# A change to a kernel

A Trainium2 kernel in raw Bass. Each change is traced through the code before it is run; then its result is given, and at the end why.

## The inputs

From the reference program:

~~~python
kernel_name = 'mk_seq_postln_d1_jaxref_r4_c9e7ab'
_drawn_inputs = setup_inputs
def setup_inputs(seed: int=0):
    np.random.seed(seed)
    _w = jnp.asarray
    def _L0_attn_setup():
        import jax, jax.numpy as jnp
        import numpy as np
        B, T, D_MODEL, D_STATE = (8, 512, 256, 64)
        key = jax.random.key(seed)
        ks = jax.random.split(key, 11)
        def lecun(k, shape):
            fan_in = shape[0]
            return jax.random.normal(k, shape, jnp.float32) / jnp.sqrt(jnp.float32(fan_in))
        return {'x': jax.random.normal(ks[0], (B, T, D_MODEL), jnp.float32), 'W_in': lecun(ks[1], (D_MODEL, D_STATE)), 'b_in': jnp.zeros((D_STATE,), jnp.float32), 'W_gate': lecun(ks[2], (D_MODEL, D_MODEL)), 'b_gate': jnp.zeros((D_MODEL,), jnp.float32), 'A': lecun(ks[3], (D_STATE, D_STATE)), 'Bm': lecun(ks[4], (D_STATE, D_STATE)), 'C': lecun(ks[5], (D_MODEL, D_STATE)), 'D': lecun(ks[6], (D_MODEL, D_STATE)), 'W_out': lecun(ks[7], (D_MODEL, D_MODEL)), 'b_out': jnp.zeros((D_MODEL,), jnp.float32)}
    _L0_attn_in = _L0_attn_setup()
    def _L0_ffn_setup():
        import jax, jax.numpy as jnp
        import numpy as np
        def _binarize(w):
            alpha = jax.lax.stop_gradient(jnp.mean(jnp.abs(w), axis=1, keepdims=True))
            bw = alpha * jnp.sign(w)
            return w + jax.lax.stop_gradient(bw - w)
        key = jax.random.key(seed)
        k1, k2, k3, k4, k5 = jax.random.split(key, 5)
        D, H = (256, 1024)
        x = jax.random.normal(k1, (64, 196, D), dtype=jnp.float32)
        w1 = jax.random.normal(k2, (H, D), dtype=jnp.float32) * 0.02
        b1 = jax.random.normal(k3, (H,), dtype=jnp.float32) * 0.02
        w2 = jax.random.normal(k4, (D, H), dtype=jnp.float32) * 0.02
        b2 = jax.random.normal(k5, (D,), dtype=jnp.float32) * 0.02
        return {'x': x, 'w1': w1, 'b1': b1, 'w2': w2, 'b2': b2}
    _L0_ffn_in = _L0_ffn_setup()
    _d = {'L0_attn_x': _L0_attn_in['x'], 'L0_attn_W_in': _L0_attn_in['W_in'], 'L0_attn_b_in': _L0_attn_in['b_in'], 'L0_attn_W_gate': _L0_attn_in['W_gate'], 'L0_attn_b_gate': _L0_attn_in['b_gate'], 'L0_attn_A': _L0_attn_in['A'], 'L0_attn_Bm': _L0_attn_in['Bm'], 'L0_attn_C': _L0_attn_in['C'], 'L0_attn_D': _L0_attn_in['D'], 'L0_attn_W_out': _L0_attn_in['W_out'], 'L0_attn_b_out': _L0_attn_in['b_out'], 'L0_ffn_w1': _L0_ffn_in['w1'], 'L0_ffn_b1': _L0_ffn_in['b1'], 'L0_ffn_w2': _L0_ffn_in['w2'], 'L0_ffn_b2': _L0_ffn_in['b2']}
    _x0 = _d['L0_attn_x']
    _d['L0_attn_x'] = jax.random.normal(jax.random.fold_in(jax.random.key(seed), 1), (2, 4096, 256), dtype=_x0.dtype)
    del _x0
    return _d
def setup_inputs(seed=0):
    import zlib
    import numpy as np
    out = dict(_drawn_inputs(seed))
    spreads = {'L0_attn_b_in': (0.0, 0.52), 'L0_attn_b_gate': (0.0, 0.727), 'L0_attn_b_out': (0.0, 0.1)}
    factors = {'L0_ffn_b1': 8.0, 'L0_ffn_b2': 2.923}
    for name, (base, spread) in spreads.items():
        noise = np.random.default_rng([zlib.crc32(name.encode()), seed]).standard_normal(out[name].shape)
        drawn = base * np.exp(spread * noise) if base else spread * noise
        out[name] = jnp.asarray(drawn.astype(out[name].dtype))
    for name, factor in factors.items():
        out[name] = (out[name] * factor).astype(out[name].dtype)
    return out
~~~

## The kernel

This version passes the check below. Parts that the changes do not touch are left out, as marked.

~~~python
from contextlib import ExitStack
import concourse.bass as bass
from concourse import mybir
F32 = mybir.dt.float32
F16 = mybir.dt.float16
F32R = mybir.dt.float32r
I32 = mybir.dt.int32
ALU = mybir.AluOpType
ACT = mybir.ActivationFunctionType
AX = mybir.AxisListType
P = 128
STEPS = 4
RING = 3
WARM = 40
LN_EPS = 1e-5
GUESS_TOLERANCE = 2.0 ** -18
X_SCALE = 1024.0
TOP = 2.0 ** 14
EXPONENT_BITS = 0x7F800000
def gated_rnn_ffn(nc, x, W_in, b_in, W_gate, b_gate, A, Bm, C, D, W_out, b_out, w1, b1, w2, b2, out):
    BATCH, T, DM = x.shape
    NS = A.shape[0]
    H = w1.shape[0]
    KD = DM // P
    HC = H // P
    CHUNKS = P // BATCH
    L = T // CHUNKS
    NB = L // STEPS
    N = STEPS * P
    T0 = L - WARM
    B0 = T0 // STEPS
    PREP = 10
    WHOLE_U = 3
    BEFORE = 5
    IN_PARTS = NB - 2
    GATE_ORDER = (9, 12, 15, 2, 5, 0, 1, 6, 7, 8, 3, 4, 10, 11, 13, 14)
    FIRST_Y = (WARM + 11 * STEPS + 2, WARM + 12 * STEPS + 2)
    FIRST_OUT = WARM + L - 7
    assert NS == 64 and KD == 2 and L % STEPS == 0 and T0 % STEPS == 0 and N == 512 and HC == 8
    assert B0 % 2 == 0 and NB % 2 == 0 and sorted(GATE_ORDER) == list(range(NB))
    assert all(GATE_ORDER[p] == (B0 + WHOLE_U + RING * p) % NB for p in range(BEFORE))
    def turned_at(t):
        return divmod(t + 2 * STEPS, STEPS)
    def pieces_at(t):
        if t < WHOLE_U * STEPS or t in FIRST_Y or FIRST_OUT <= t < FIRST_OUT + STEPS:
            return 0
        return 1 if turned_at(t)[0] < NB + 1 and t < NB * STEPS - 7 else 2 if t < NB * STEPS - STEPS else 3
    def pieces_before(t):
        return sum(pieces_at(i) for i in range(t))
    def gate_half_done(g):
        return next((t for t in range(WARM + L) if pieces_before(t + 1) >= 6 * g + 6), WARM + L)
    x_rows = x.rearrange("b (c s) d -> (b c) s d", s=L)
    out_rows = out.rearrange("b (c s) d -> (b c) s d", s=L)
    with ExitStack() as ctx:
        def sb(name, shape, dt=F32):
            return ctx.enter_context(nc.sbuf_tensor(name, shape, dt))
        def sem(name):
            return ctx.enter_context(nc.semaphore(name))
        xT = sb("xT", [P, NB, KD, N])
        with nc.sbuf_tensor("gT_parts", [P, NB, KD, N], F32R) as gT_parts:
            pass
        gT = sb("gT", [P, NB, KD, N])
        hu = sb("hu", [P, L + 1, P])
        with nc.sbuf_tensor("w_in", [P, KD, P], F32) as w_in:
            pass
        cd_lo = sb("cd_lo", [P, DM], F32R)
        w_gate = sb("w_gate", [P, KD, DM])
        w_out_hi = sb("w_out_hi", [P, KD, DM], F32R)
        w_out_lo = sb("w_out_lo", [P, KD, DM], F32R)
        w_rec = sb("w_rec", [P, P])
        with nc.sbuf_tensor("w_pack", [P, KD, P], F32R) as w_pack:
            pass
        cd_hi = sb("cd_hi", [P, DM], F32R)
        w1s = sb("w1s", [P, HC, KD, P], F16)
        w2s = sb("w2s", [P, KD, HC, P], F16)
        b_in_col = sb("b_in_col", [P, 1])
        b_gate_col = sb("b_gate_col", [P, KD])
        b1_col = sb("b1_col", [P, HC])
        alpha1 = sb("alpha1", [P, HC])
        alpha2 = sb("alpha2", [P, KD])
        alpha2_row = sb("alpha2_row", [P, DM])
        half_b_out = sb("half_b_out", [P, DM])
        b2_row = sb("b2_row", [P, DM])
        ident = sb("ident", [P, P])
        small = sb("small", [P, 32])
        neg_half = sb("neg_half", [P, STEPS])
        neg_one = sb("neg_one", [P, STEPS])
        eps = sb("eps", [P, STEPS])
        flag_i = sb("flag_i", [1, 1], I32)
        with nc.sbuf_tensor("xg_hi", [P, 2, KD, N], F32R) as xg_hi, nc.sbuf_tensor("xg_lo", [P, 2, KD, N], F32R) as xg_lo:
            pass
        x_load = sb("x_load", [P, STEPS, DM])
        hu_hi = sb("hu_hi", [P, STEPS, P], F32R)
        hu_lo = sb("hu_lo", [P, STEPS, P], F32R)
        ys_hi = sb("ys_hi", [P, KD, N], F32R)
        ys_lo = sb("ys_lo", [P, KD, N], F32R)
        x1_rows = sb("x1_rows", [P, STEPS, DM])
        with nc.sbuf_tensor("w_gate_hi", [P, KD, DM], F32R) as w_gate_hi, \
                nc.sbuf_tensor("w_gate_lo", [P, KD, DM], F32R) as w_gate_lo:
            pass
        hid = sb("hid", [P, 3, 2, N], F16)
        stats = sb("stats", [P, 2, STEPS, 6])
        moments = sb("moments", [P, 2, STEPS, 2])
        rstd1 = sb("rstd1", [P, STEPS])
        rstd2 = sb("rstd2", [P, NB, STEPS])
        shift2 = sb("shift2", [P, NB, STEPS])
        bank = [ctx.enter_context(nc.psum_tensor(f"bank{i}", [P, N], F32)) for i in range(8)]
        s_win = sem("w_in_in")
        s_bin = sem("b_in_in")
        s_wrec = sem("recurrence_weights_in")
        s_wb = sem("gate_weights_in")
        s_wc = sem("late_weights_in")
        s_w12 = sem("ffn_weights_in")
        s_x0 = [sem(f"first_step_in{i}") for i in range(STEPS)]
        s_xin = [sem(f"x_block_in{i}") for i in range(RING)]
        s_const = sem("constants_ready")
        s_ident = sem("identity_steps")
        s_zero = sem("zero_tile_ready")
        s_h0 = sem("initial_state_ready")
        s_xt = sem("x_transposed")
        s_xtr = sem("xT_ready")
        s_umm = sem("u_product")
        s_u = sem("u_ready")
        s_scan = sem("scan_product")
        s_h = sem("state_ready")
        s_wgs = sem("w_gate_parts_ready")
        s_xgh = [sem(f"gate_x_hi_ready{i}") for i in range(2)]
        s_xgl = [sem(f"gate_x_parts_ready{i}") for i in range(2)]
        s_gmm = sem("gate_product")
        s_g = sem("gate_ready")
        s_cmp = sem("compare_steps")
        s_cnt = sem("mismatches_counted")
        s_flag = sem("flag_ready")
        s_rscan = sem("repair_product")
        s_rh = sem("repair_state")
        s_done = sem("states_final")
        s_prep = sem("prep_chain")
        s_sgn = sem("signs_ready")
        s_cdp = sem("cd_transposed")
        s_cd = sem("cd_ready")
        s_xph = sem("x_high_part_ready")
        s_xpl = sem("x_low_part_ready")
        s_wp = sem("w_in_parts_ready")
        s_uc = sem("u_rest_copied")
        s_wt = sem("sign_weights_turned")
        s_mt = sem("bound_transposed")
        s_m1 = sem("bound_reduced")
        s_mb = sem("bound_broadcast")
        s_a2p = sem("alpha2_broadcast")
        s_dg = sem("alpha2_diagonal")
        s_scale = sem("scales_ready")
        s_hb = sem("half_bias_ready")
        s_again = sem("products_after_repair")
        s_redo = sem("first_block_after_repair")
        s_huhi = sem("hu_hi_ready")
        s_hulo = sem("hu_lo_ready")
        s_ymm = sem("y_product")
        s_yd = sem("y_less_x_ready")
        s_t = sem("gated_y_ready")
        s_ys = sem("ys_ready")
        s_yhi = sem("ys_hi_ready")
        s_ylo = sem("ys_lo_ready")
        s_wsplit = sem("w_out_parts_ready")
        s_omm = sem("out_product")
        s_xl = sem("x_reloaded")
        s_xb = sem("x_plus_bias_ready")
        s_sum1 = sem("first_sum_ready")
        s_sp1 = sem("first_spread_ready")
        s_v1 = sem("first_moments_ready")
        s_e1 = sem("first_variance_with_eps")
        s_rs1 = sem("first_rstd_ready")
        s_sp2 = sem("second_spread_ready")
        s_v2 = sem("second_moments_ready")
        s_e2 = sem("second_norm_steps")
        s_rs2 = sem("second_scale_and_shift_ready")
        s_x1 = sem("x1_ready")
        s_x1t = sem("x1_transposed")
        s_xhi = sem("x1_hi_ready")
        s_xlo = sem("x1_lo_ready")
        s_x1c = sem("x1_rows_copied")
        s_xtd = sem("x1_parts_turned")
        s_x1b = sem("residual_ready")
        s_f1 = sem("hidden_product")
        s_gelu = sem("gelu_ready")
        s_hhi = sem("hidden_hi_ready")
        s_hlo = sem("hidden_lo_ready")
        s_f2 = sem("ffn_product")
        s_f2_first = sem("last_ffn_product_first_pair")
        s_scaled = sem("ffn_scaled")
        s_r2 = sem("ffn_residual_ready")
        s_or = sem("out_ready")
        s_or_pool = sem("out_ready_by_gpsimd")
        s_or_last = sem("last_out_ready")
        s_last_sum = sem("last_sum_ready")
        s_last_root = sem("last_roots")
        s_last_shift = sem("last_shift_ready")
        s_st = sem("out_stored")
        y0_hu_hi, y0_hu_lo = (gT_parts[:, 10, i].rearrange("p (s r) -> p s r", r=P) for i in range(2))
        y0_stage = gT[:, 11]
        y0_hi = gT_parts[:, 13]
        y0_lo = gT_parts[:, 14]
        redo_stage = x1_rows[:, :, :].rearrange("p s d -> p (s d)").rearrange("p (k n) -> p k n", k=KD)
        ident16 = hid[:, 2, 1, 0:P]
        zeros = hid[:, 0, 0, :]
        def xrow_buf(slot):
            return gT[:, 6 + slot].rearrange("p k n -> p (k n)").rearrange("p (s d) -> p s d", d=DM)
        def parts_of(o):
            place, other = divmod(o - WHOLE_U, RING)
            if other:
                return xg_hi[:, 1], xg_lo[:, 1]
            return (gT_parts[:, 0], gT_parts[:, 1]) if place % 2 else (xg_hi[:, 0], xg_lo[:, 0])
        u_rest = hid[:, 2, 0, :].bitcast(F32)
        def pair_of(which):
            return bank[which][:, :].rearrange("p (e d) -> p e d", d=DM)
        def rows_of(buf, n):
            return buf[:, n].rearrange("p k n -> p (k n)").rearrange("p (s d) -> p s d", d=DM)
# ... lines 217 to 240 left out
        HALVES = (slice(0, NS), slice(NS, P))
        PAIRS = ((0, 1), (2, 3))
        HIDDEN_BANKS = (3, 4, 5)
        TURNED = 2
        def beside(n, half):
            return hu[HALVES[half], bass.ds(n * STEPS + (1 - half), STEPS), :]
        def y_bank(n, m):
            return bank[2 + m if n < 2 else 2]
        def out_bank(n, pair):
            return bank[(4 if n == 0 else 6) + pair]
        def due(b):
            return 0 <= b < NB
# ... lines 253 to 275 left out
            def load_x(b):
                sp.wait_ge(s_sum1, b * 2)
                sp.dma_start(x_load[:, :, :], x_rows[:, b * STEPS:(b + 1) * STEPS, :]).then_inc(s_xl, 16)
            def turn(b, pair):
                sp.wait_ge(s_xlo, b * 2 + pair + 1)
                sp.dma_start(x1T[:, b, pair].rearrange("p h s k r -> p (h s k) r"),
                             x1_parts[:, b, pair].rearrange("p h c -> p (h c)"), transpose=True).then_inc(s_xtd, 16)
            def store(b):
                sp.wait_ge(s_or, b + 1)
                sp.dma_start(out_rows[:, b * STEPS:(b + 1) * STEPS, :], rows_of(gT, b)).then_inc(s_st, 16)
# ... lines 286 to 303 left out
        def _(pool):
# ... lines 305 to 328 left out
            pool.tensor_tensor(w_pack[:, :, 0:NS], w_in[:, :, NS:P], w_pack[:, :, NS:P].bitcast(F32),
                               ALU.subtract).then_inc(s_wp, 1)
            pool.wait_ge(s_wb, 32)
            pool.wait_ge(s_umm, 1)
            pool.tensor_copy(w_gate_hi[:, :, :], w_gate[:, :, :]).then_inc(s_wgs, 1)
            pool.wait_ge(s_wgs, 1)
            pool.tensor_tensor(w_gate_lo[:, :, :], w_gate[:, :, :], w_gate_hi[:, :, :].bitcast(F32),
                               ALU.subtract).then_inc(s_wgs, 1)
            for o in range(WHOLE_U, NB):
                high, low = parts_of(o)
                j = (B0 + o) % NB
                for half in range(2):
                    at = slice(half * (N // 2), (half + 1) * (N // 2))
                    pool.wait_ge(s_xph, (o - WHOLE_U) * 2 + half + 1)
                    pool.tensor_tensor(low[:, :, at], xT[:, j, :, at], high[:, :, at].bitcast(F32),
                                       ALU.subtract).then_inc(s_xpl, 1)
            def hu_low(b, half):
                pool.wait_ge(s_huhi, b * 2 + half + 1)
                high, low = (hu_hi, hu_lo) if b > 0 else (y0_hu_hi, y0_hu_lo)
                pool.tensor_tensor(low[HALVES[half], :, :], beside(b, half), high[HALVES[half], :, :].bitcast(F32),
                                   ALU.subtract).then_inc(s_hulo, 1)
                pool.wait_ge(s_hulo, b * 2 + half + 1)
            def mix(b, m):
                pool.wait_ge(s_t, b * KD + m + 1)
                pool.tensor_tensor(gT[:, b, m, :], gT[:, b, m, :], xT[:, b, m, :], ALU.add).then_inc(s_ys, 1)
            def ys_low(b, m):
                pool.wait_ge(s_yhi, b * KD + m + 1)
                whole, high, low = (gT[:, b], ys_hi, ys_lo) if b > 0 else (y0_stage, y0_hi, y0_lo)
                pool.tensor_tensor(low[:, m, :], whole[:, m, :], high[:, m, :].bitcast(F32),
                                   ALU.subtract).then_inc(s_ylo, 1)
            def add_bias(b):
                pool.wait_ge(s_xl, b * 16 + 16)
                pool.tensor_tensor(x_load[:, :, :], x_load[:, :, :],
                                   half_b_out[:, None, :].broadcast_to([P, STEPS, DM]), ALU.add).then_inc(s_xb, 1)
            def residual(b):
                if b < TURNED:
                    pool.wait_ge(s_x1, b * 2 + 2)
                else:
                    pool.wait_ge(s_x1c, (b - TURNED + 1) * 2)
                    pool.wait_ge(s_xtd, (b - TURNED + 1) * 32)
                pool.tensor_tensor(rows_of(gT, b), x1_rows[:, :, :],
                                   b2_row[:, None, :].broadcast_to([P, STEPS, DM]), ALU.add).then_inc(s_x1b, 1)
            def first_rstd(b, pair):
                tiles = slice(2 * pair, 2 * pair + 2)
                pool.wait_ge(s_v1, b * 2 + pair + 1)
                pool.tensor_tensor(rstd1[:, tiles], moments[:, 0, tiles, 1], eps[:, tiles], ALU.add).then_inc(s_e1, 1)
                pool.wait_ge(s_e1, b * 2 + pair + 1)
                pool.tensor_tensor(rstd1[:, tiles], rstd1[:, tiles], neg_half[:, tiles], ALU.pow).then_inc(s_rs1, 1)
            def second_rstd(b, tiles, moments_done, steps_done):
                pool.wait_ge(s_v2, moments_done)
                pool.tensor_tensor(rstd2[:, b, tiles], moments[:, 1, tiles, 1], eps[:, tiles], ALU.add)
                pool.tensor_tensor(shift2[:, b, tiles], moments[:, 1, tiles, 0], neg_one[:, tiles],
                                   ALU.mult).then_inc(s_e2, 1)
                pool.wait_ge(s_e2, steps_done + 1)
                pool.tensor_tensor(rstd2[:, b, tiles], rstd2[:, b, tiles], neg_half[:, tiles], ALU.pow).then_inc(s_e2, 1)
                pool.wait_ge(s_e2, steps_done + 2)
                pool.tensor_tensor(shift2[:, b, tiles], shift2[:, b, tiles], rstd2[:, b, tiles],
                                   ALU.mult).then_inc(s_rs2, 1)
            ALL_TILES = slice(0, STEPS)
# ... lines 388 to 409 left out
            def gate_x_low(place):
                pool.wait_ge(s_xgh[0], (place - BEFORE - 1) // 2 + 1)
                for k in range(KD):
                    pool.tensor_tensor(xg_lo[:, 0, k, :], xT[:, GATE_ORDER[place], k, :], xg_hi[:, 0, k, :].bitcast(F32),
                                       ALU.subtract).then_inc(s_xgl[0], 1)
            for place in (6, 8, 10):
                gate_x_low(place)
# ... lines 417 to 472 left out
        def _(act):
# ... lines 474 to 495 left out
            def u_copy(o, half):
                act.wait_ge(s_umm, o * 2 + half + 1)
                act.wait_ge(s_u, o * 2 + half)
                nc.scalar.activation(u_rest[NS:P, :], bank[4 + half][0:NS, 0:N // 2], ACT.Copy).then_inc(s_uc, 1)
            def sign_quarter(which, quarter):
                stage, sign = ((w1_stage, w1_sgn), (w2_stage, w2_sgn))[which]
                at = slice(quarter * 2, quarter * 2 + 2) if which == 0 else slice(None)
                cols = slice(None) if which == 0 else slice(quarter * (H // 4), (quarter + 1) * (H // 4))
                if quarter == 0:
                    act.wait_ge(s_w12, 32)
                done = nc.scalar.activation(sign[:, at, cols], stage[:, at, cols], ACT.Sign)
                if quarter == 3:
                    done.then_inc(s_sgn, 1)
            SIGN_STEPS = (28, 32, 34, 38, 40, 44, 46, 50)
# ... lines 510 to 540 left out
            def ys_high(b, m):
                act.wait_ge(s_ys, b * KD + m + 1)
                if m == 0 and b > 0:
                    act.wait_ge(s_omm, b * 2)
                nc.scalar.activation(ys_hi[:, m, :], gT[:, b, m, :], ACT.Copy).then_inc(s_yhi, 1)
            def x1_hi(b, pair):
                if b < TURNED:
                    act.wait_ge(s_x1t, b * 2 + pair + 1)
                    high = x1T[:, b, pair, 0].rearrange("p s k r -> p (s k r)")
                else:
                    act.wait_ge(s_x1, b * 2 + pair + 1)
                    high = x1_parts[:, b, pair, 0]
                nc.scalar.activation(high, bank[6 + pair][:, :], ACT.Copy, scale=X_SCALE).then_inc(s_xhi, 1)
            def x1_copy(b, pair):
                act.wait_ge(s_xlo, b * 2 + pair + 1)
                act.wait_ge(s_x1b, b)
                nc.scalar.activation(x1_rows[:, 2 * pair:2 * pair + 2, :], pair_of(6 + pair), ACT.Copy).then_inc(s_x1c, 1)
            def hu_high(b, half):
                if half == 0 and b > 1:
                    act.wait_ge(s_ymm, b * KD)
                elif half == 0:
                    act.wait_ge(s_gmm, IN_PARTS * KD)
                nc.scalar.activation(hu_hi[HALVES[half], :, :], beside(b, half), ACT.Copy).then_inc(s_huhi, 1)
            def hidden_gelu(b, c):
                which = HIDDEN_BANKS[c % 3]
                act.wait_ge(s_f1, b * HC + c + 1)
                nc.scalar.activation(bank[which][:, :], bank[which][:, :], ACT.Gelu, bias=b1_col[:, c:c + 1],
                                     scale=alpha1[:, c:c + 1]).then_inc(s_gelu, 1)
            def hidden_hi(b, c):
                act.wait_ge(s_gelu, b * HC + c + 1)
                if b > 0 or c >= 3:
                    act.wait_ge(s_f2, b * HC + c - 2 if c >= 3 else b * HC + (-1, 0, -2)[c])
                nc.scalar.activation(hid[:, c % 3, 0, :], bank[HIDDEN_BANKS[c % 3]][:, :], ACT.Copy,
                                     scale=hid_scale[:, 0:1]).then_inc(s_hhi, 1)
            def second_norm(b, t):
                act.wait_ge(s_rs2, b + 1)
                done = nc.scalar.activation(rows_of(gT, b)[:, t, :], rows_of(gT, b)[:, t, :], ACT.Identity,
                                            bias=shift2[:, b, t:t + 1], scale=rstd2[:, b, t:t + 1])
                if t == STEPS - 1:
                    done.then_inc(s_or, 1)
# ... lines 581 to 687 left out
        def _(pe):
            def transpose_step(o, s):
                if s % 2 == 0 and o > 0:
                    pe.wait_ge(s_xtr, (o - 1) * 2 + s // 2 + 1)
                if s == 0 and o > 0:
                    pe.wait_ge(s_xin[o % RING], 16 * (o // RING + (1 if o % RING else 0)))
                for k in range(KD):
                    at = (s % 2 * KD + k) * P
                    done = nc.tensor.transpose(bank[s // 2][:, at:at + P], xrow_buf(o % RING)[:, s, k * P:(k + 1) * P],
                                               ident[:, :])
                done.then_inc(s_xt, 1)
            def u_whole(o, half):
                j = (B0 + o) % NB
                pe.wait_ge(s_xtr, o * 2 + half + 1)
                for k in range(KD):
                    done = nc.tensor.matmul(bank[4 + half][:, 0:N // 2], w_in[:, k, :],
                                            xT[:, j, k, half * (N // 2):(half + 1) * (N // 2)],
                                            start=(k == 0), stop=(k == KD - 1))
                done.then_inc(s_umm, 1)
            def u_part(o, half, part):
                pe.wait_ge((s_xph, s_xpl)[part], (o - WHOLE_U) * 2 + half + 1)
                for k in range(KD):
                    done = nc.tensor.matmul(bank[4 + half][:, 0:N // 2], w_pack[:, k, :],
                                            parts_of(o)[part][:, k, half * (N // 2):(half + 1) * (N // 2)],
                                            start=(part == 0 and k == 0), stop=(part == 1 and k == KD - 1))
                if part == 1:
                    done.then_inc(s_umm, 1)
            def scan_step(t, parity, done_sem):
                nc.tensor.matmul(bank[6 + parity][:, 0:P], w_rec[:, :], hu[:, t, :],
                                 start=True, stop=True).then_inc(done_sem, 1)
            def keep_warm(products, cols):
                for i in range(products):
                    nc.tensor.matmul(bank[7][:, 0:cols], zeros[:, 0:P], zeros[:, 0:cols], start=True, stop=True)
# ... lines 721 to 733 left out
            def gate_product(place, m, k):
                if k == 0:
                    pe.wait_ge(s_g, place * KD - KD + m + 1)
                done = nc.tensor.matmul(bank[m][:, :], w_gate[:, k, m * P:(m + 1) * P], xT[:, GATE_ORDER[place], k, :],
                                        start=(k == 0), stop=(k == KD - 1))
                if k == KD - 1:
                    done.then_inc(s_gmm, 1)
# ... lines 741 to 760 left out
            def y_of(n, m, done_sem):
                cols = slice(m * P, (m + 1) * P)
                high, low = (hu_hi, hu_lo) if n > 0 or done_sem is s_again else (y0_hu_hi, y0_hu_lo)
                parts = ((cd_hi, high), (cd_lo, high), (cd_hi, low))
                for i, (w, rows) in enumerate(parts):
                    done = nc.tensor.matmul(y_bank(n, m)[:, :], w[:, cols], rows[:, :, :].rearrange("p s r -> p (s r)"),
                                            start=(i == 0), stop=(i == len(parts) - 1))
                done.then_inc(done_sem, 1)
            def y_products(n, m):
                if n == 0:
                    pe.wait_ge(s_prep, 10)
                pe.wait_ge(s_hulo, n * 2 + 2)
                if n > 1 or (n == 1 and m == 0):
                    pe.wait_ge(s_t, n * KD + m)
                y_of(n, m, s_ymm)
            def out_of(n, tile, done_sem=None):
                pair, e = divmod(tile, 2)
                rows = slice(tile * P, (tile + 1) * P)
                high, low = (ys_hi, ys_lo) if n > 0 or done_sem is s_again else (y0_hi, y0_lo)
                parts = [(ys, w, k) for k in range(KD)
                         for ys, w in ((high[:, k, rows], w_out_hi), (high[:, k, rows], w_out_lo),
                                       (low[:, k, rows], w_out_hi))]
                for i, (ys, w, k) in enumerate(parts):
                    done = nc.tensor.matmul(out_bank(n, pair)[:, e * DM:(e + 1) * DM], ys, w[:, k, :],
                                            start=(i == 0), stop=(i == len(parts) - 1))
                if e == 1:
                    done.then_inc(s_omm if done_sem is None else done_sem, 1)
            def out_products(n, pair):
                pe.wait_ge(s_ylo, n * KD + KD)
                if n <= TURNED:
                    pe.wait_ge(s_xlo, n * 2 - 1 + pair)
                else:
                    pe.wait_ge(s_x1c, (n - TURNED) * 2 - 1 + pair)
                for tile in PAIRS[pair]:
                    out_of(n, tile)
# ... lines 796 to 864 left out
            def gate_half(place, m):
                for k in range(KD):
                    gate_product(place, m, k)
# ... lines 868 to 875 left out
            with pe.If(differ):
                with pe.Fori(0, CHUNKS) as r:
                    with pe.Fori(0, L // 2) as j:
                        for s in range(2):
                            pe.wait_ge(s_rh, r * (L + 1) + j * 2 + s + 1)
                            scan_step(j * 2 + s, s, s_rscan)
                pe.wait_ge(s_redo, 2)
                for m in range(KD):
                    y_of(0, m, s_again)
                pe.wait_ge(s_redo, 2 + 5 * KD)
                for tile in range(STEPS):
                    out_of(0, tile, s_again)
            def x1_transposes(n, pair):
                pe.wait_ge(s_x1, n * 2 + pair + 1)
                for e in range(2):
                    for k in range(KD):
                        at = (e * KD + k) * P
                        done = nc.tensor.transpose(bank[6 + pair][:, at:at + P],
                                                   x1_rows[:, 2 * pair + e, k * P:(k + 1) * P], ident[:, :])
                done.then_inc(s_x1t, 1)
# ... lines 896 to 967 left out
            out_products(1, 1)
            hidden(0, 2)
            ffn_out(0, 0)
            hidden(0, 3)
            ffn_out(0, 1)
            hidden(0, 4)
            x1_transposes(1, 0)
            y_products(3, 0)
            hidden(0, 5)
            ffn_out(0, 2)
            ffn_out(0, 3)
            hidden(0, 6)
            x1_transposes(1, 1)
            out_products(2, 0)
            hidden(0, 7)
            ffn_out(0, 4)
            for n in range(1, NB - 1):
                iteration(n)
            hidden(NB - 1, 0)
            ffn_out(NB - 2, 5)
            hidden(NB - 1, 1)
            ffn_out(NB - 2, 6)
            ffn_out(NB - 2, 7)
            hidden(NB - 1, 2)
            hidden(NB - 1, 3)
            hidden(NB - 1, 4)
            ffn_out(NB - 1, 0)
            ffn_out(NB - 1, 1)
            hidden(NB - 1, 5)
            ffn_out(NB - 1, 2)
            hidden(NB - 1, 6)
            ffn_out(NB - 1, 3)
            hidden(NB - 1, 7)
            for c in range(4, HC):
                ffn_out(NB - 1, c)
        @block.vector
        def _(dve):
            def x_out(o, half):
                j = (B0 + o) % NB
                dve.wait_ge(s_xt, o * STEPS + half * 2 + 2)
                at = half * (N // 2)
                nc.vector.tensor_copy(xT[:, j, :, at:at + N // 2].rearrange("p k (s r) -> p s k r", r=P),
                                      bank[half][:, :].rearrange("p (s k r) -> p s k r", s=2, k=KD)).then_inc(s_xtr, 1)
            def x_high(o, half):
                j = (B0 + o) % NB
                place, other = divmod(o - WHOLE_U, RING)
                dve.wait_ge(s_xtr, o * 2 + half + 1)
                if other == 0 and place > 1 and half == 0:
                    dve.wait_ge(s_gmm, (place - 1) * KD)
                at = slice(half * (N // 2), (half + 1) * (N // 2))
                nc.vector.tensor_copy(parts_of(o)[0][:, :, at], xT[:, j, :, at]).then_inc(s_xph, 1)
            def u_out(o, half):
                j = (B0 + o) % NB
                steps = hu[NS:P, j * STEPS + half * 2:j * STEPS + half * 2 + 2, :].rearrange("p s r -> p (s r)")
                product = bank[4 + half][NS:P, 0:N // 2]
                if o < WHOLE_U:
                    dve.wait_ge(s_umm, o * 2 + half + 1)
                    nc.vector.tensor_scalar(steps, product, b_in_col[NS:P, :], None, ALU.add).then_inc(s_u, 1)
                else:
                    dve.wait_ge(s_uc, (o - WHOLE_U) * 2 + half + 1)
                    nc.vector.scalar_tensor_tensor(out=steps, in0=product, scalar=b_in_col[NS:P, :], in1=u_rest[NS:P, :],
                                                   op0=ALU.add, op1=ALU.add).then_inc(s_u, 1)
            def gate_x_hi(place):
                slot = place % 2
                if place > BEFORE:
                    dve.wait_ge(s_gmm, (place - 1) * KD)
                nc.vector.tensor_copy(xg_hi[:, slot, :, :], xT[:, GATE_ORDER[place], :, :]).then_inc(s_xgh[slot], 1)
            def gate_x_lo(place):
                dve.wait_ge(s_xgh[1], (place - BEFORE) // 2 + 1)
                nc.vector.tensor_tensor(xg_lo[:, 1, :, :], xT[:, GATE_ORDER[place], :, :], xg_hi[:, 1, :, :].bitcast(F32),
                                        ALU.subtract).then_inc(s_xgl[1], KD)
            x_out(0, 0)
            dve.wait_ge(s_bin, 16)
            u_out(0, 0)
            x_out(0, 1)
            u_out(0, 1)
            x_out(1, 0)
            x_out(1, 1)
            u_out(1, 0)
            x_out(2, 0)
            u_out(1, 1)
            x_out(2, 1)
            x_out(3, 0)
            u_out(2, 0)
            x_high(3, 0)
            x_out(3, 1)
            u_out(2, 1)
            x_high(3, 1)
            for o in range(2, NB - 1):
                if o >= WHOLE_U:
                    u_out(o, 1)
                    x_out(o + 1, 1)
                    x_high(o + 1, 1)
                if o + 2 < NB:
                    x_out(o + 2, 0)
                u_out(o + 1, 0)
                if o + 2 < NB:
                    x_high(o + 2, 0)
            gate_x_hi(5)
            u_out(NB - 1, 1)
            gate_x_lo(5)
            dve.wait_ge(s_w12, 32)
            nc.vector.tensor_reduce(alpha1[:, :], w1_stage, AX.X, ALU.add, apply_absolute_value=True)
            gate_x_hi(6)
            nc.vector.tensor_reduce(alpha2[:, :], w2_stage, AX.X, ALU.add, apply_absolute_value=True).then_inc(s_prep, 1)
            gate_x_hi(7)
            gate_x_lo(7)
            dve.wait_ge(s_prep, 1)
            dve.wait_ge(s_wc, 96)
            nc.vector.tensor_copy(w_out_hi[:, :, :], w_out_stage).then_inc(s_wsplit, 1)
            dve.wait_ge(s_wsplit, 1)
            nc.vector.tensor_tensor(w_out_lo[:, :, :], w_out_stage, w_out_hi[:, :, :].bitcast(F32),
                                    ALU.subtract).then_inc(s_wsplit, 1)
            dve.wait_ge(s_wsplit, 2)
            nc.vector.memset(ones, 1.0)
            gate_x_hi(8)
            dve.wait_ge(s_const, 3)
            for k in range(KD):
                nc.vector.tensor_scalar(diag[:, k, :], ident[:, :], alpha2[:, k:k + 1], 1.0 / H, ALU.mult,
                                        ALU.mult).then_inc(s_dg, 1)
            nc.vector.scalar_tensor_tensor(out=abs_b1, in0=b1_col[:, :], scalar=-1.0, in1=b1_col[:, :], op0=ALU.mult,
                                           op1=ALU.max).then_inc(s_prep, 1)
            dve.wait_ge(s_prep, 2)
            nc.vector.tensor_tensor(bound, alpha1[:, :], abs_b1, ALU.add).then_inc(s_prep, 1)
            dve.wait_ge(s_prep, 3)
            nc.vector.tensor_reduce(bound_max, bound, AX.X, ALU.max).then_inc(s_prep, 1)
            nc.vector.tensor_scalar(alpha1[:, :], alpha1[:, :], 1.0 / (DM * X_SCALE), None, ALU.mult).then_inc(s_prep, 1)
            gate_x_hi(9)
            gate_x_lo(9)
            gate_x_hi(10)
            nc.vector.tensor_scalar(half_b_out[:, :], half_b_out[:, :], 0.5, None, ALU.mult).then_inc(s_hb, 1)
            dve.wait_ge(s_cdp, 1)
            nc.vector.tensor_copy(cd_hi[:, :], bank[2][:, 0:DM]).then_inc(s_cd, 1)
            dve.wait_ge(s_cd, 1)
            nc.vector.tensor_tensor(cd_lo[:, :], bank[2][:, 0:DM], cd_hi[:, :].bitcast(F32), ALU.subtract).then_inc(s_cd, 1)
            dve.wait_ge(s_mt, 1)
            nc.vector.tensor_reduce(bound_all, bank[4][0:1, 0:P], AX.X, ALU.max).then_inc(s_m1, 1)
            def first_y_high(half):
                dve.wait_ge(s_h, 1 + WARM + STEPS)
                dve.wait_ge(s_sgn, 2)
                nc.vector.tensor_copy(y0_hu_hi[HALVES[half], :, :], beside(0, half)).then_inc(s_huhi, 1)
            gate_x_hi(11)
            first_y_high(0)
            first_y_high(1)
            gate_x_lo(11)
            dve.wait_ge(s_mb, 1)
            nc.vector.tensor_scalar(bound_pow, bank[5][:, 0:1], 2.0 ** -100, None, ALU.max).then_inc(s_prep, 1)
            dve.wait_ge(s_prep, 6)
            nc.vector.tensor_single_scalar(bound_pow.bitcast(I32), bound_pow.bitcast(I32), EXPONENT_BITS,
                                           ALU.bitwise_and).then_inc(s_prep, 1)
            dve.wait_ge(s_prep, 7)
            nc.vector.tensor_scalar(inv_scale, bound_pow, 1.0 / TOP, None, ALU.mult).then_inc(s_prep, 1)
            dve.wait_ge(s_prep, 8)
            nc.vector.reciprocal(hid_scale, inv_scale).then_inc(s_prep, 1)
            dve.wait_ge(s_a2p, 1)
            nc.vector.tensor_scalar(alpha2_row[:, :], bank[3][:, 0:DM], inv_scale, None, ALU.mult).then_inc(s_prep, 1)
            gate_x_hi(12)
            def less_x(n, m):
                dve.wait_ge(s_ymm, n * KD + m + 1)
                nc.vector.tensor_tensor(y_bank(n, m)[:, :], y_bank(n, m)[:, :], xT[:, n, m, :],
                                        ALU.subtract).then_inc(s_yd, 1)
            def gate_y(n, m):
                dve.wait_ge(s_yd, n * KD + m + 1)
                nc.vector.tensor_tensor(gT[:, n, m, :], y_bank(n, m)[:, :], gT[:, n, m, :], ALU.mult).then_inc(s_t, 1)
            def first_gate(m):
                dve.wait_ge(s_yd, m + 1)
                nc.vector.tensor_tensor(y_bank(0, m)[:, :], y_bank(0, m)[:, :], gT[:, 0, m, :], ALU.mult).then_inc(s_t, 1)
            def first_mix(m):
                dve.wait_ge(s_t, m + 1)
                nc.vector.tensor_tensor(y0_stage[:, m, :], y_bank(0, m)[:, :], xT[:, 0, m, :], ALU.add).then_inc(s_ys, 1)
            def first_high(m):
                dve.wait_ge(s_ys, m + 1)
                nc.vector.tensor_copy(y0_hi[:, m, :], y0_stage[:, m, :]).then_inc(s_yhi, 1)
            less_x(0, 0)
            gate_x_hi(13)
            first_gate(0)
            gate_x_lo(13)
            first_mix(0)
            less_x(0, 1)
            first_gate(1)
            first_high(0)
            first_mix(1)
            first_high(1)
            dve.wait_ge(s_h, 1 + WARM + L)
            nc.vector.tensor_tensor(gap, end_state, guess, ALU.subtract).then_inc(s_cmp, 1)
            dve.wait_ge(s_cmp, 1)
            nc.vector.tensor_reduce(gap_max, gap, AX.XY, ALU.max, apply_absolute_value=True).then_inc(s_cmp, 1)
            dve.wait_ge(s_cmp, 2)
            nc.vector.tensor_scalar(gap_flag, gap_max, GUESS_TOLERANCE, None, ALU.is_gt).then_inc(s_cmp, 1)
            dve.wait_ge(s_cnt, 1)
            nc.vector.tensor_copy(flag_i[:, :], bank[2][0:1, 0:1]).then_inc(s_flag, 1)
            dve.wait_ge(s_flag, 1)
            differ = dve.value_load(flag_i[0:1, 0:1], min_val=0, max_val=NS)
            with dve.If(differ):
                dve.wait_ge(s_omm, 2)
                nc.vector.tensor_copy(guess, end_state).then_inc(s_rh, 1)
                with dve.Fori(1, CHUNKS) as r:
                    dve.wait_ge(s_rh, r * (L + 1))
                    nc.vector.tensor_copy(guess, end_state).then_inc(s_rh, 1)
                dve.wait_ge(s_rh, CHUNKS * (L + 1))
                nc.vector.tensor_copy(hu_hi[HALVES[0], :, :], beside(0, 0)).then_inc(s_redo, 1)
                dve.wait_ge(s_redo, 1)
                nc.vector.tensor_tensor(hu_lo[HALVES[0], :, :], beside(0, 0),
                                        hu_hi[HALVES[0], :, :].bitcast(F32), ALU.subtract).then_inc(s_redo, 1)
                for m in range(KD):
                    y = y_bank(0, m)[:, :]
                    dve.wait_ge(s_again, m + 1)
                    nc.vector.tensor_tensor(y, y, xT[:, 0, m, :], ALU.subtract).then_inc(s_redo, 1)
                    dve.wait_ge(s_redo, 3 + 5 * m)
                    nc.vector.tensor_tensor(y, y, gT[:, 0, m, :], ALU.mult).then_inc(s_redo, 1)
                    dve.wait_ge(s_redo, 4 + 5 * m)
                    nc.vector.tensor_tensor(redo_stage[:, m, :], y, xT[:, 0, m, :], ALU.add).then_inc(s_redo, 1)
                    dve.wait_ge(s_redo, 5 + 5 * m)
                    nc.vector.tensor_copy(ys_hi[:, m, :], redo_stage[:, m, :]).then_inc(s_redo, 1)
                    dve.wait_ge(s_redo, 6 + 5 * m)
                    nc.vector.tensor_tensor(ys_lo[:, m, :], redo_stage[:, m, :], ys_hi[:, m, :].bitcast(F32),
                                            ALU.subtract).then_inc(s_redo, 1)
                dve.wait_ge(s_again, KD + 2)
            nc.vector.tensor_copy(small[:, 31:32], inv_scale).then_inc(s_done, 1)
            nc.vector.tensor_copy(small[:, 30:31], inv_scale).then_inc(s_scale, 1)
            def out_pair(n, pair):
                return out_bank(n, pair)[:, :].rearrange("p (e d) -> p e d", d=DM)
            def first_sum(n, pair):
                dve.wait_ge(s_omm, n * 2 + pair + 1)
                dve.wait_ge(s_xb, n + 1)
                nc.vector.scalar_tensor_tensor(out=out_pair(n, pair), in0=x_load[:, 2 * pair:2 * pair + 2, :], scalar=2.0,
                                               in1=out_pair(n, pair), op0=ALU.mult, op1=ALU.add).then_inc(s_sum1, 1)
            def first_spread(n, pair):
                dve.wait_ge(s_sum1, n * 2 + pair + 1)
                for e in range(2):
                    done = nc.vector.bn_stats(stats[:, 0, 2 * pair + e, :], out_bank(n, pair)[:, e * DM:(e + 1) * DM])
                done.then_inc(s_sp1, 1)
            def first_moments(n, pair):
                dve.wait_ge(s_sp1, n * 2 + pair + 1)
                for t in PAIRS[pair]:
                    done = nc.vector.bn_aggr(moments[:, 0, t, :], stats[:, 0, t, :])
                done.then_inc(s_v1, 1)
            def first_norm(n, pair):
                dve.wait_ge(s_rs1, n * 2 + pair + 1)
                if n < TURNED and n > 0:
                    dve.wait_ge(s_x1b, n)
                for e in range(2):
                    t = 2 * pair + e
                    row = out_bank(n, pair)[:, e * DM:(e + 1) * DM]
                    done = nc.vector.tensor_scalar(x1_rows[:, t, :] if n < TURNED else row, row,
                                                   moments[:, 0, t, 0:1], rstd1[:, t:t + 1], ALU.subtract, ALU.mult)
                done.then_inc(s_x1, 1)
            def x1_lo(n, pair):
                dve.wait_ge(s_xhi, n * 2 + pair + 1)
                if n < TURNED:
                    high, low = (x1T[:, n, pair, h].rearrange("p s k r -> p (s k r)") for h in range(2))
                else:
                    high, low = (x1_parts[:, n, pair, h] for h in range(2))
                nc.vector.scalar_tensor_tensor(out=low, in0=bank[6 + pair][:, :], scalar=X_SCALE, in1=high,
                                               op0=ALU.mult, op1=ALU.subtract).then_inc(s_xlo, 1)
            def hidden_lo(n, c):
                dve.wait_ge(s_hhi, n * HC + c + 1)
                nc.vector.scalar_tensor_tensor(out=hid[:, c % 3, 1, :], in0=bank[HIDDEN_BANKS[c % 3]][:, :],
                                               scalar=hid_scale[:, 0:1], in1=hid[:, c % 3, 0, :], op0=ALU.mult,
                                               op1=ALU.subtract).then_inc(s_hlo, 1)
            def ffn_scale(n, pair):
                dve.wait_ge(s_f2, n * HC + HC)
                nc.vector.tensor_tensor(pair_of(pair), pair_of(pair),
                                        alpha2_row[:, None, :].broadcast_to([P, 2, DM]), ALU.mult).then_inc(s_scaled, 1)
            def second_sum(n, pair):
                rows = rows_of(gT, n)[:, 2 * pair:2 * pair + 2, :]
                dve.wait_ge(s_x1b, n + 1)
                dve.wait_ge(s_scaled, n * 2 + pair + 1)
                nc.vector.tensor_tensor(rows, pair_of(pair), rows, ALU.add).then_inc(s_r2, 1)
            def second_spread(n, pair):
                dve.wait_ge(s_r2, n * 2 + pair + 1)
                if pair == 0 and n > 0:
                    dve.wait_ge(s_v2, n)
                for t in PAIRS[pair]:
                    done = nc.vector.bn_stats(stats[:, 1, t, :], rows_of(gT, n)[:, t, :])
                done.then_inc(s_sp2, 1)
            def second_moments(n):
                dve.wait_ge(s_sp2, n * 2 + 2)
                if n > 0:
                    dve.wait_ge(s_rs2, n)
                for t in range(STEPS):
                    done = nc.vector.bn_aggr(moments[:, 1, t, :], stats[:, 1, t, :])
                done.then_inc(s_v2, 1)
            def iteration(n):
                if due(n - 2):
                    second_moments(n - 2)
                if due(n + 1):
                    first_sum(n + 1, 0)
                    first_spread(n + 1, 0)
                if due(n - 1):
                    hidden_lo(n - 1, 6)
                if due(n + 1):
                    first_moments(n + 1, 0)
                if due(n + 2):
                    less_x(n + 2, 1)
                if due(n - 1):
                    hidden_lo(n - 1, 7)
                if due(n + 1):
                    first_sum(n + 1, 1)
                    first_norm(n + 1, 0)
                    first_spread(n + 1, 1)
                if due(n + 2):
                    gate_y(n + 2, 1)
                if due(n + 1):
                    first_moments(n + 1, 1)
                if due(n):
                    hidden_lo(n, 0)
                if due(n - 1):
                    ffn_scale(n - 1, 0)
                    ffn_scale(n - 1, 1)
                    second_sum(n - 1, 0)
                    second_sum(n - 1, 1)
                if due(n):
                    hidden_lo(n, 1)
                if due(n + 1):
                    first_norm(n + 1, 1)
                    x1_lo(n + 1, 0)
                if due(n):
                    hidden_lo(n, 2)
                if due(n + 1):
                    x1_lo(n + 1, 1)
                if due(n):
                    hidden_lo(n, 3)
                if due(n - 1):
                    second_spread(n - 1, 0)
                if due(n + 3):
                    less_x(n + 3, 0)
                if due(n - 1):
                    second_spread(n - 1, 1)
                if due(n):
                    hidden_lo(n, 4)
                if due(n + 3):
                    gate_y(n + 3, 0)
                if due(n):
                    hidden_lo(n, 5)
            first_sum(0, 0)
            first_spread(0, 0)
            first_moments(0, 0)
            first_sum(0, 1)
            first_spread(0, 1)
            first_moments(0, 1)
            less_x(1, 0)
            gate_y(1, 0)
            first_norm(0, 0)
            first_norm(0, 1)
            less_x(1, 1)
            gate_y(1, 1)
            x1_lo(0, 0)
            x1_lo(0, 1)
            less_x(2, 0)
            gate_y(2, 0)
            first_sum(1, 0)
            first_spread(1, 0)
            first_moments(1, 0)
            less_x(2, 1)
            hidden_lo(0, 0)
            gate_y(2, 1)
            first_sum(1, 1)
            hidden_lo(0, 1)
            first_spread(1, 1)
            first_norm(1, 0)
            hidden_lo(0, 2)
            first_moments(1, 1)
            hidden_lo(0, 3)
            less_x(3, 0)
            first_norm(1, 1)
            hidden_lo(0, 4)
            x1_lo(1, 0)
            gate_y(3, 0)
            hidden_lo(0, 5)
            x1_lo(1, 1)
            for n in range(1, NB - 1):
                iteration(n)
            hidden_lo(NB - 2, 6)
            second_moments(NB - 3)
            hidden_lo(NB - 2, 7)
            hidden_lo(NB - 1, 0)
            hidden_lo(NB - 1, 1)
            for pair in range(2):
                ffn_scale(NB - 2, pair)
            for pair in range(2):
                second_sum(NB - 2, pair)
            hidden_lo(NB - 1, 2)
            second_spread(NB - 2, 0)
            hidden_lo(NB - 1, 3)
            second_spread(NB - 2, 1)
            hidden_lo(NB - 1, 4)
            second_moments(NB - 2)
            for c in range(5, HC):
                hidden_lo(NB - 1, c)
            def last_scale(pair):
                dve.wait_ge(s_f2_first if pair == 0 else s_f2, 1 if pair == 0 else NB * HC)
                if pair == 1:
                    dve.wait_ge(s_x1b, NB)
                nc.vector.tensor_tensor(pair_of(0) if pair == 0 else x1_rows[:, 2:4, :], pair_of(pair),
                                        alpha2_row[:, None, :].broadcast_to([P, 2, DM]), ALU.mult).then_inc(s_scaled, 1)
            def last_moments(pair):
                if pair == 0:
                    dve.wait_ge(s_rs2, NB - 1)
                dve.wait_ge(s_sp2, NB * 2 - 1 + pair)
                for t in PAIRS[pair]:
                    done = nc.vector.bn_aggr(moments[:, 1, t, :], stats[:, 1, t, :])
                done.then_inc(s_v2, 1)
            last_scale(0)
# ... lines 1372 to 1384 left out
            for t in PAIRS[1]:
                row = rows_of(gT, NB - 1)[:, t, :]
                done = nc.vector.tensor_scalar(row, row, moments[:, 1, t, 0:1], rstd2[:, NB - 1, t:t + 1],
                                               ALU.subtract, ALU.mult)
            done.then_inc(s_or_last, 1)
_INS = ['L0_attn_x', 'L0_attn_W_in', 'L0_attn_b_in', 'L0_attn_W_gate', 'L0_attn_b_gate', 'L0_attn_A', 'L0_attn_Bm',
        'L0_attn_C', 'L0_attn_D', 'L0_attn_W_out', 'L0_attn_b_out', 'L0_ffn_w1', 'L0_ffn_b1', 'L0_ffn_w2', 'L0_ffn_b2']
def kernel(**inputs):
# ... lines 1393 to 1398 left out
    for name in _INS:
        a = _np.ascontiguousarray(inputs[name])
        arrays[f"in_{name}"] = a
        args.append(nc.dram_tensor(f"in_{name}", a.shape, _mybir.dt.from_np(a.dtype), kind="ExternalInput").ap())
    shape = arrays["in_L0_attn_x"].shape
    args.append(nc.dram_tensor("out_rows", shape, _mybir.dt.float32, kind="ExternalOutput").ap())
# ... lines 1405 to 1408 left out
~~~

## The check

Each version is built for the chip and then run in the instruction-level simulator with its race detector on. The run must end, and the outputs must be finite and agree with the reference within bounds. A version can fail by a data race, a semaphore race, a deadlock, NaN or inf, wrong values, a read of memory that it has not written, or a refusal by the build. The simulator fills memory that was never written with NaN and refuses most reads of bytes that still belong to an earlier tile.

## Change 1, to the kernel above

~~~diff
--- before.py
+++ after.py
@@ -13,7 +13,7 @@
 RING = 3
 WARM = 40
 LN_EPS = 1e-5
-GUESS_TOLERANCE = 2.0 ** -18
+GUESS_TOLERANCE = 2.0 ** -60
 X_SCALE = 1024.0
 TOP = 2.0 ** 14
 EXPONENT_BITS = 0x7F800000
~~~

### Trace

1. One hunk. `GUESS_TOLERANCE` goes from 2^-18 to 2^-60. Its one printed use is the immediate of `nc.vector.tensor_scalar(gap_flag, gap_max, GUESS_TOLERANCE, None, ALU.is_gt)`. It touches no buffer, bank, shape or index directly. Through `flag_i` it can change whether `If(differ)` is taken.

2. Legality: 2^-60 is a normal fp32 value, and the immediate of this VectorE `is_gt` is fp32. The operation and its operands are unchanged. `differ` is loaded with `min_val=0, max_val=NS`. The count is copied from `bank[2][0:1, 0:1]`. If it counts one flag per state row it is at most 64, which equals NS. The counting matmul is not among the printed lines.

3. Which branch runs? `gap` is `end_state` minus `guess` after `dve.wait_ge(s_h, 1 + WARM + L)`. A warm-up of 40 steps leaves a gap that may lie anywhere from zero to about 2^-18. Above 2^-60 practically any differing fp32 bit counts, so the repair branch is likely taken. With no difference the kernel behaves as before. The branch therefore needs tracing.

4. Repair counts: BATCH=2 gives CHUNKS=64 and L=64. DVE waits `s_omm` ≥ 2, copies `guess`, and `s_rh` becomes 1. PE at r=0, j=0, s=0 waits for 1 and multiplies into bank 6, incrementing `s_rscan`. ScalarE must answer with one `s_rh` per step; its branch is left out. After 64 answers `s_rh` is 65. DVE at r=1 waits for 65 and makes it 66; PE waits 1*65+0+1=66. At r=32 the DVE wait is 2080 and PE's first is 2081. At r=63, PE's last wait is 63*65+62+1+1=4159, and the last answer makes 4160, which is DVE's final `CHUNKS * (L + 1)`. The numbers agree.

5. Can different increments of `s_rh` meet one wait? DVE increments only after a full round, and PE cannot start the next round before DVE's increment. Each value then has one possible source, given one answer per product.

6. Does the first `guess` copy race with readers of `hu`? `s_omm` ≥ 2 follows block 0's products. Those follow `s_hulo`, hence `hu_low(0, half)`, which read `beside(0, half)`. `dve.wait_ge(s_omm, 2)` orders the copy after those reads.

7. Redo counts: DVE makes `s_redo` 1 with `hu_hi` and 2 with `hu_lo`. PE waits for 2 and issues two `y_of(0, m, s_again)`. For m=0 DVE makes 3..7, waiting 3, 4, 5, 6 between; for m=1 it makes 8..12, waiting 8 through 11. PE waits `2 + 5 * KD` = 12. `out_of` increments on tiles 1 and 3, so `s_again` ends at 4, which meets `KD + 2`. No deadlock arises here.

8. Redo operands: `y_of` reads all 128 partitions of `hu_hi` and `hu_lo`, while DVE's redo writes only `HALVES[0]`. Who fills `HALVES[1]` with block 0's u? No printed line does. The ScalarE and GpSimd regions that could do so are left out, so this stays open and cannot carry a fault. The gate `gT[:, 0, m, :]` is intact, since `first_gate` writes its product into `y_bank(0, m)` instead. `redo_stage` is `x1_rows`, whose writers and copies printed under that name come later.

9. Does later work overrun redo buffers? `ys_high(1, 0)` waits `s_omm` ≥ 2, already met before the redo. It also needs `s_ys` from `mix(1, 0)`, hence `s_t` from `gate_y(1, 0)`. That DVE instruction comes after `dve.wait_ge(s_again, KD + 2)`, so PE has finished reading `ys_hi`. `first_sum(0, 0)` is also behind that wait, protecting banks 4 and 5. `hu_high(1, 0)` has only the `s_gmm` wait in its printed body; its call site, perhaps behind `s_done`, is left out.

10. Do the redo writes hit live gate operands? `hu_hi` and `ys_hi` appear to reuse the `xg_hi`/`xg_lo` space. DVE reaches them after the PE-made `s_cnt` and thousands of scan products. The Trainium skill on TensorE says matmuls complete in program order, so gate products ahead of the repair loop have finished reading. The exact placement is in left-out lines.

11. Values: each round passes every chunk's end state to the next chunk, so 64 rounds settle the whole sequence. Block 0 is recomputed from the repaired state. Results should match the reference at least as well.

12. Forecast: the repair path probably runs, and its printed counters balance. The riskiest access is the second half of `hu_hi` in the redone product, whose writer is not visible. The line closing most later hazards is `dve.wait_ge(s_again, KD + 2)`. A pass is expected, with some doubt over the unseen ScalarE and GpSimd branches.

Verdict before the run: it passes the check (chance of passing: 77 in 100).

### Result

The version read memory that it had not written, or went out of bounds.

~~~text
RuntimeError: Attempt to read data for sbuf tensor hu_hi (id: 37) accessed memory that's potentially conflicting with
  - xg_hi (line 90, 
~~~

## Trying a fix

The message names a read of `hu_hi` (id 37) over bytes still held by `xg_hi`, whose line number is 90; the rest is cut. This is the gap left open in step 8. Slot 1 of `xg_hi` lies under `hu_hi` and `hu_lo`. The repair branch, which `GUESS_TOLERANCE = 2.0 ** -60` makes run, writes only `HALVES[0]` of both, partitions 0 to 63. `y_of(0, m, s_again)` then reads all 128. A repair must supply block 0's inputs in `HALVES[1]` of both tiles before `s_redo` reaches 2. The same slip in `hu_lo` is mended too.

~~~diff
--- before.py
+++ after.py
@@ -1166,6 +1166,9 @@
                     nc.vector.tensor_copy(guess, end_state).then_inc(s_rh, 1)
                 dve.wait_ge(s_rh, CHUNKS * (L + 1))
+                nc.vector.tensor_copy(hu_hi[HALVES[1], :, :], beside(0, 1))
                 nc.vector.tensor_copy(hu_hi[HALVES[0], :, :], beside(0, 0)).then_inc(s_redo, 1)
                 dve.wait_ge(s_redo, 1)
+                nc.vector.tensor_tensor(hu_lo[HALVES[1], :, :], beside(0, 1),
+                                        hu_hi[HALVES[1], :, :].bitcast(F32), ALU.subtract)
                 nc.vector.tensor_tensor(hu_lo[HALVES[0], :, :], beside(0, 0),
                                         hu_hi[HALVES[0], :, :].bitcast(F32), ALU.subtract).then_inc(s_redo, 1)
~~~

Both tiles are whole before PE passes `s_redo` 2. The added instructions carry no increment and stand before the counted ones on the same engine, as in the `bn_stats` loops, so no count moves. Both inputs of the added subtraction start at partition 64. No space is added. The remaining risk is a second fault in the rest of the repair path, or a left-out ScalarE or GpSimd access to `hu_hi` that overlaps the new writes. Chance of passing: 77 in 100.

The patched version passed the check.

The run confirms that filling `HALVES[1]` of `hu_hi` and `hu_lo` clears the refusal, and that the rest of the repair branch then passes; the patched version was not run on a chip. The patch cures the fault: the redone product now reads block 0's u. It keeps the new tolerance and adds no wait. The `hu_hi` and `hu_lo` edits ran only together, so neither is proven alone.

## Why change 1 failed

The deciding rule is the checker's: most reads of a tensor are refused while its bytes still belong to an earlier one.

Before the change, these lines were protected by never running: with the tolerance at 2^-18 the flag stayed clear, since the same read would otherwise have been refused and that version passed. The normal path keeps block 0's u half elsewhere, since `first_y_high` writes it to `y0_hu_hi` and `hu_low(0, 1)` to `y0_hu_lo`.

A chip would be harmed too, though not run: by the code, `cd_hi` and `cd_lo` would multiply leftover gate input instead of u, giving a wrong y for block 0.

The trace in hindsight. Step 8 found the place but ruled it out as a fault, and step 12 forecast a pass though it still called this access the riskiest: "The ScalarE and GpSimd regions that could do so are left out, so this stays open". Printed lines argued against an unseen writer. Block 0's two `s_huhi` increments come from `first_y_high`, so the printed `hu_high` serves later blocks. `hu_low` sends block 0 to `y0_hu_lo`. The DVE redo, which had only half 0, releases PE with its own two `s_redo` increments.

Step 11 then claimed "Block 0 is recomputed from the repaired state", assuming the half that step 8 had not closed.

Step 10 examined the reuse only for overwritten gate operands, not for stale bytes being read. The overlap can be read from the printed scopes, which give `xg_hi` 8192 bytes per partition, equal to `x_load` 4096 plus `hu_hi` 2048 plus `hu_lo` 2048, in that order.

The counts in steps 4 and 7 hold, also in the patched version, whose added instructions carry no increment. Step 3 was right that the branch likely runs.

To carry over. When a changed threshold makes a rarely taken branch run, list for each operand the branch reads which partitions it fills itself. Where the normal path keeps that data in another buffer, the remaining partitions may hold a freed tensor's bytes.
